# A change to a kernel

A Trainium2 kernel in Tile for eight cores. Each change is traced through the code before it is run; then its result is given, and at the end why.

## The inputs

From the reference program:

~~~python
kernel_name = 'mk_seq_postln_d1_jaxref_r4_de4dec'
~~~

The reference program's inputs, by name, type and shape, before any split over the cores:

~~~text
L0_attn_x: bfloat16 [2, 2048, 256]
L0_attn_Wq: bfloat16 [256, 256]
L0_attn_bq: bfloat16 [256]
L0_attn_Wk: bfloat16 [256, 256]
L0_attn_bk: bfloat16 [256]
L0_attn_Wv: bfloat16 [256, 256]
L0_attn_bv: bfloat16 [256]
L0_attn_Wo: bfloat16 [256, 256]
L0_attn_bo: bfloat16 [256]
L0_ffn_gate_w: bfloat16 [8, 256]
L0_ffn_wg: bfloat16 [8, 128, 256]
L0_ffn_wu: bfloat16 [8, 128, 256]
L0_ffn_wd: bfloat16 [8, 256, 128]
L0_ffn_sg: bfloat16 [128, 256]
L0_ffn_su: bfloat16 [128, 256]
L0_ffn_sd: bfloat16 [256, 128]
~~~

## The kernel

This version passes the check below.

~~~python
import ml_dtypes
import numpy as np
import concourse.bass as bass
from concourse import mybir
BF = mybir.dt.bfloat16
F32 = mybir.dt.float32
ACT = mybir.ActivationFunctionType
ALU = mybir.AluOpType
AX = mybir.AxisListType
S = 2048
NQ = 512
DH = 16
EPS = 1e-5
def input_shard_spec():
    return {"L0_attn_x": ("core_a", None, None)}
def _tables():
    t = np.arange(S, dtype=np.float64)
    inv = 1.0 / 10000.0 ** (np.arange(0, DH, 2, dtype=np.float64) / DH)
    fr = np.repeat(t[:, None] * inv[None, :], 2, axis=-1)
    base = (np.arange(0, DH, 2, dtype=np.float64) + 0.4 * DH) / (1.4 * DH)
    power = (t - S // 2) / 512.0
    sc = base[None, :] ** power[:, None]
    sc = np.concatenate((sc, sc), axis=-1)
    cos, sin = np.cos(fr), np.sin(fr)
    qc, qs = cos * sc / 16.0, sin * sc / 16.0
    kc, ks = cos / sc, sin / sc
    bf = ml_dtypes.bfloat16
    kt = np.zeros((128, 4, 2, 512), np.float32)
    qt = np.zeros((8, 128, 2, NQ), np.float32)
    for p in range(128):
        d = p % 16
        kt[p, :, 0], kt[p, :, 1] = kc[:, d].reshape(4, 512), ks[:, d].reshape(4, 512)
        for core in range(8):
            c = core % 4
            qt[core, p, 0], qt[core, p, 1] = qc[c::4, d], qs[c::4, d]
    rot = np.zeros((128, 128), np.float32)
    for h in range(8):
        for d in range(16):
            j = 16 * h + d
            if d % 2 == 0:
                rot[j + 1, j] = -1.0
            else:
                rot[j - 1, j] = 1.0
    mask = np.ones((8, 128, 128), np.float32)
    for core in range(8):
        for i in range(32):
            mask[core, min(128, 4 * i + core % 4 + 1) :, i] = 0.0
    rows = np.zeros((128, 8), np.float32)
    for p in range(128):
        rows[p, p // 16] = 1.0
    hm = np.repeat(rows[:, :, None], 128, axis=2).reshape(128, 1024)
    cst = np.concatenate([np.eye(128), rot], axis=1)
    return (kt.astype(bf), qt.astype(bf), mask.astype(bf), cst.astype(bf), hm.astype(bf))
def kernel(tc, ins, outs):
    nc = tc.nc
    out = outs[0]
    kt_np, qt_np, mask_np, cst_np, rows_np = _tables()
    kt_d = nc.inline_tensor(kt_np, name="rope_k")
    qt_d = nc.inline_tensor(qt_np, name="rope_q")
    mask_d = nc.inline_tensor(mask_np, name="cmask")
    cst_d = nc.inline_tensor(cst_np, name="cst")
    rows_d = nc.inline_tensor(rows_np, name="rowsel")
    x = ins["L0_attn_x"]
    pid = nc.sync.partition_id()
    with tc.sbuf_pool(name="res", bufs=1) as res, tc.sbuf_pool(name="work", bufs=2) as wk, tc.psum_pool(
        name="ps_s", bufs=2
    ) as ps_s, tc.psum_pool(name="ps_o", bufs=1) as ps_o, tc.psum_pool(name="ps_m", bufs=3) as ps_m:
        def T(shape, name, dt=BF):
            return res.tile(shape, dt, name=name)
        def W(shape, name, dt=BF, bufs=2):
            return wk.tile(shape, dt, name=name, tag=name, bufs=bufs)
        def M(shape, dt=F32):
            return ps_m.tile(shape, dt, name="mps", tag="mps")
        cst = T([128, 256], "cst_sb")
        ident = cst[:, 0:128]
        x_sb = [T([128, 4, 256], f"x_sb{n}") for n in range(4)]
        xq = [T([128, 256], f"xq{j}") for j in range(4)]
        wsb = [T([128, 2, 256], f"w{i}") for i in range(4)]
        ktab = [T([128, 2, 512], f"ktab{n}") for n in range(4)]
        qtab = [T([128, 2, 128], "qtab0"), T([128, 2, 384], "qtab1")]
        cmask = T([128, 128], "cmask_sb")
        hmask = T([128, 8, 128], "hmask_sb")
        bcol = T([128, 6], "bcol")
        brow = T([1, 256], "brow")
        gw = T([8, 256], "gw")
        wgu = T([128, 2, 9, 256], "wgu")
        wdn = T([128, 2, 9, 128], "wdn")
        xv = x[0].rearrange("(n k p) d -> n p k d", p=128, k=4)
        xo = x[0].rearrange("(j p c) d -> j p c d", p=128, c=4)
        wnames = ["L0_attn_Wq", "L0_attn_Wv", "L0_attn_Wk", "L0_attn_Wo"]
        wv = [ins[n][:, :].rearrange("(k p) d -> p k d", p=128) for n in wnames]
        def load_xq(j):
            nc.sync.dma_start(out=xq[j][:], in_=xo[j][:, bass.ds(pid % 4, 1), :].rearrange("p c d -> p (c d)"))
        qd = qt_d[bass.ds(pid, 1)].rearrange("a p c q -> p (a c) q")
        nc.scalar.dma_start(out=cst[:], in_=cst_d[:])
        nc.scalar.dma_start(out=wsb[1][:], in_=wv[1])
        nc.sync.dma_start(out=x_sb[0][:], in_=xv[0])
        nc.scalar.dma_start(out=wsb[0][:], in_=wv[0])
        with nc.allow_non_contiguous_dma("bias columns"):
            for i, n in enumerate(["L0_attn_bq", "L0_attn_bv", "L0_attn_bk"]):
                nc.gpsimd.dma_start(out=bcol[:, 2 * i : 2 * i + 2], in_=ins[n][:].rearrange("(k p) -> p k", p=128))
        nc.scalar.dma_start(out=ktab[0][:], in_=kt_d[:, 0])
        load_xq(0)
        nc.sync.dma_start(out=qtab[0][:], in_=qd[:, :, 0:128])
        nc.scalar.dma_start(out=hmask[:].rearrange("p h q -> p (h q)"), in_=rows_d[:])
        nc.sync.dma_start(out=cmask[:], in_=mask_d[bass.ds(pid, 1)].rearrange("a p q -> p (a q)"))
        nc.sync.dma_start(out=wsb[2][:], in_=wv[2])
        for j in range(1, 4):
            load_xq(j)
        nc.sync.dma_start(out=qtab[1][:], in_=qd[:, :, 128:512])
        nc.sync.dma_start(out=x_sb[1][:], in_=xv[1])
        nc.sync.dma_start(out=ktab[1][:], in_=kt_d[:, 1])
        nc.sync.dma_start(out=wsb[3][:], in_=wv[3])
        nc.sync.dma_start(out=brow[:], in_=ins["L0_attn_bo"][:].rearrange("(o d) -> o d", o=1))
        nc.sync.dma_start(out=wgu[:, 0, 0:8], in_=ins["L0_ffn_wg"][:, :, :].rearrange("e f d -> f e d"))
        nc.sync.dma_start(out=wgu[:, 1, 0:8], in_=ins["L0_ffn_wu"][:, :, :].rearrange("e f d -> f e d"))
        nc.sync.dma_start(out=wgu[:, 0, 8], in_=ins["L0_ffn_sg"][:, :])
        nc.sync.dma_start(out=wgu[:, 1, 8], in_=ins["L0_ffn_su"][:, :])
        for dc in range(2):
            nc.sync.dma_start(out=wdn[:, dc, 0:8], in_=ins["L0_ffn_wd"][:, 128 * dc : 128 * dc + 128, :].rearrange("e p f -> p e f"))
            nc.sync.dma_start(out=wdn[:, dc, 8], in_=ins["L0_ffn_sd"][128 * dc : 128 * dc + 128, :])
        nc.sync.dma_start(out=gw[:], in_=ins["L0_ffn_gate_w"][:, :])
        for n in range(2, 4):
            nc.sync.dma_start(out=x_sb[n][:], in_=xv[n])
            nc.sync.dma_start(out=ktab[n][:], in_=kt_d[:, n])
        warm = T([1, 1], "warm", F32)
        nc.vector.memset(warm[:], 0.0)
        nc.scalar.activation(out=warm[:], in_=warm[:], func=ACT.Exp)
        ones = T([1, 128], "ones")
        nc.vector.memset(ones[:], 1.0)
        mhalf = T([128, 1], "mhalf", F32)
        nc.vector.memset(mhalf[:], -0.5)
        vaug = [T([128, 4, 16, 17], f"vaug{n}") for n in range(4)]
        for n in range(4):
            nc.gpsimd.memset(vaug[n][:, :, :, 16:17], 1.0)
        pz = [[T([128, 4, 128], f"pz{r}{i}") for i in range(4)] for r in range(1, 4)]
        for r in range(1, 4):
            for i in range(4):
                nc.gpsimd.memset(pz[r - 1][i][:, :, 0 : 32 * r], 0.0)
        wqk = [[T([128, 2, 256], f"wqk{i}{dc}") for dc in range(2)] for i in range(2)]
        bias = T([128, 2, 4], "bias", F32)
        def prep_w(i, dc, eng):
            ps = M([128, 512])
            for P in range(2):
                nc.tensor.matmul(
                    ps[:, 256 * P : 256 * P + 256], lhsT=wsb[i][:, P, 128 * dc : 128 * dc + 128], rhs=cst[:], start=True, stop=True
                )
            eng(out=wqk[i][dc][:], in_=ps[:].rearrange("p (a b) -> p a b", a=2))
        def prep_bias():
            bps = M([128, 8])
            for r in range(2):
                nc.tensor.matmul(bps[:, 4 * r : 4 * r + 4], lhsT=cst[:, 128 * r : 128 * r + 128], rhs=bcol[:, 0:4], start=True, stop=True)
            nc.vector.tensor_copy(out=bias[:].rearrange("p a b -> p (a b)"), in_=bps[:])
        wvT = T([128, 2, 256], "wvT")
        woT = T([128, 2, 256], "woT")
        def prep_wT(src, dst, eng):
            ps = M([128, 2, 256], BF)
            for dc in range(2):
                for P in range(2):
                    nc.tensor.transpose(ps[:, dc, 128 * P : 128 * P + 128], src[:, P, 128 * dc : 128 * dc + 128], ident)
            eng(out=dst[:], in_=ps[:])
        xT = [T([128, 2, 512], f"xT{n}") for n in range(4)]
        def make_xT(n, eng):
            ps = M([128, 2, 512], BF)
            for j in range(4):
                for dc in range(2):
                    nc.tensor.transpose(ps[:, dc, 128 * j : 128 * j + 128], x_sb[n][:, j, 128 * dc : 128 * dc + 128], ident)
            eng(out=xT[n][:], in_=ps[:])
        xqT = [T([128, 2, 128], "xqT0"), T([128, 2, 384], "xqT1")]
        def make_xqT(g, eng):
            js = [0] if g == 0 else [1, 2, 3]
            ps = M([128, 2, 128 * len(js)], BF)
            for a, j in enumerate(js):
                for dc in range(2):
                    nc.tensor.transpose(ps[:, dc, 128 * a : 128 * a + 128], xq[j][:, 128 * dc : 128 * dc + 128], ident)
            eng(out=xqT[g][:], in_=ps[:])
        kp = [[T([128, 512], f"k{P}{n}") for n in range(4)] for P in range(2)]
        qm = [[T([128, 8, 128], f"qm{P}{j}") for j in range(4)] for P in range(2)]
        def rope_mm(i, P, r, src, n):
            ps = M([128, n])
            for dc in range(2):
                nc.tensor.matmul(ps[:], lhsT=wqk[i][dc][:, P, 128 * r : 128 * r + 128], rhs=src[:, dc], start=dc == 0, stop=dc == 1)
            return ps
        def rope_mul(i, P, r, ps, tab, n):
            tt = W([128, n], f"rt{r}_{n}")
            nc.vector.scalar_tensor_tensor(
                out=tt[:], in0=ps[:], scalar=bias[:, r, 2 * i + P : 2 * i + P + 1], in1=tab[:, r], op0=ALU.add, op1=ALU.mult
            )
            return tt
        def make_k(P, n, add_eng):
            a = rope_mul(1, P, 0, rope_mm(1, P, 0, xT[n], 512), ktab[n], 512)
            b = rope_mul(1, P, 1, rope_mm(1, P, 1, xT[n], 512), ktab[n], 512)
            add_eng.tensor_tensor(out=kp[P][n][:], in0=a[:], in1=b[:], op=ALU.add)
        def make_q(P, g):
            n = 128 if g == 0 else 384
            a = rope_mul(0, P, 0, rope_mm(0, P, 0, xqT[g], n), qtab[g], n)
            b = rope_mul(0, P, 1, rope_mm(0, P, 1, xqT[g], n), qtab[g], n)
            q = W([128, n], f"qrot{n}")
            nc.vector.tensor_tensor(out=q[:], in0=a[:], in1=b[:], op=ALU.add)
            return q
        def mask_q(P, g, q, js):
            for j in js:
                src = q[:] if g == 0 else q[:, 128 * (j - 1) : 128 * j]
                nc.vector.tensor_tensor(out=qm[P][j][:], in0=src.unsqueeze(1).to_broadcast([128, 8, 128]), in1=hmask[:], op=ALU.mult)
        def make_v(n, k2):
            ps = M([128, 2, 256])
            for j in range(2):
                kt = 2 * k2 + j
                for dc in range(2):
                    nc.tensor.matmul(ps[:, j], lhsT=xT[n][:, dc, 128 * kt : 128 * kt + 128], rhs=wvT[:, dc], start=dc == 0, stop=dc == 1)
            nc.vector.tensor_copy(out=vaug[n][:, 2 * k2 : 2 * k2 + 2, :, 0:16], in_=ps[:].rearrange("p j (h d) -> p j h d", d=16))
        dve, act, pool = nc.vector, nc.scalar, nc.gpsimd
        prep_w(1, 0, dve.tensor_copy)
        prep_w(1, 1, act.copy)
        prep_bias()
        make_xT(0, act.copy)
        prep_w(0, 0, dve.tensor_copy)
        prep_w(0, 1, dve.tensor_copy)
        make_xqT(0, act.copy)
        make_k(0, 0, dve)
        mask_q(0, 0, make_q(0, 0), [0])
        make_k(1, 0, dve)
        mask_q(1, 0, make_q(1, 0), [0])
        prep_wT(wsb[2], wvT, act.copy)
        make_v(0, 0)
        make_v(0, 1)
        wguT = [T([128, 2, 2, 128], f"wguT{e}") for e in range(9)]
        wdT = [T([128, 256], f"wdT{e}") for e in range(9)]
        gT = T([128, 2, 8], "gT")
        xqb = [T([128, 256], f"xqb{j}", F32) for j in range(4)]
        bkb = T([128, 2, 128], "bkb")
        def prep_gu(e):
            ps = M([128, 4, 128], BF)
            for w in range(2):
                for dc in range(2):
                    nc.tensor.transpose(ps[:, 2 * w + dc], wgu[:, w, e, 128 * dc : 128 * dc + 128], ident)
            nc.vector.tensor_copy(out=wguT[e][:], in_=ps[:].rearrange("p (w c) f -> p w c f", w=2))
        def prep_d(e):
            ps = M([128, 2, 128], BF)
            for dc in range(2):
                nc.tensor.transpose(ps[:, dc], wdn[:, dc, e], ident)
            nc.vector.tensor_scalar(out=wdT[e][:], in0=ps[:].rearrange("p a b -> p (a b)"), scalar1=0.5, scalar2=None, op0=ALU.mult)
        def prep_gate():
            ps = M([128, 2, 8], BF)
            for dc in range(2):
                nc.tensor.transpose(ps[:, dc], gw[:, 128 * dc : 128 * dc + 128], ident[0:8, 0:8])
            nc.vector.tensor_copy(out=gT[:], in_=ps[:])
        def prep_rb():
            ps = M([128, 256])
            for dc in range(2):
                nc.tensor.matmul(ps[:], lhsT=bkb[:, dc], rhs=woT[:, dc], start=dc == 0, stop=False)
            nc.tensor.matmul(ps[:], lhsT=ones[:], rhs=brow[:], start=False, stop=True)
            for j in range(4):
                nc.vector.tensor_tensor(out=xqb[j][:], in0=ps[:], in1=xq[j][:], op=ALU.add)
        def prep_bkb():
            for dc in range(2):
                nc.gpsimd.tensor_copy(out=bkb[:, dc], in_=bcol[:, 4 + dc : 5 + dc].to_broadcast([128, 128]))
        done = set()
        def bg_prep():
            make_xqT(1, dve.tensor_copy)
            yield
            qs = []
            for P in range(2):
                qs.append(make_q(P, 1))
                yield
                mask_q(P, 1, qs[P], [1])
                yield
            done.add("q1")
            make_xT(1, dve.tensor_copy)
            yield
            for P in range(2):
                make_k(P, 1, pool)
                yield
            for k2 in range(2):
                make_v(1, k2)
                yield
            done.add("kv1")
            mask_q(0, 1, qs[0], [2])
            mask_q(1, 1, qs[1], [2])
            yield
            prep_wT(wsb[3], woT, dve.tensor_copy)
            prep_bkb()
            yield
            mask_q(0, 1, qs[0], [3])
            mask_q(1, 1, qs[1], [3])
            yield
            prep_rb()
            yield
            done.add("wo")
            prep_gate()
            for e in range(9):
                prep_gu(e)
                yield
            for e in range(9):
                prep_d(e)
                if e % 2:
                    yield
            done.add("moe")
            for n in range(2, 4):
                make_xT(n, dve.tensor_copy)
                yield
                for P in range(2):
                    make_k(P, n, pool)
                    yield
                for k2 in range(2):
                    make_v(n, k2)
                    yield
                done.add(f"kv{n}")
        fin = [T([128, 256], f"fin{j}") for j in range(4)]
        every = [T([128, 8, 256], f"every{j}") for j in range(4)]
        x1 = [T([128, 256], f"x1_{j}", F32) for j in range(4)]
        def ln_stats(src):
            st = W([128, 6], "lnst", F32)
            nc.vector.bn_stats(out=st[:], in_=src)
            mv = W([128, 2], "lnmv", F32)
            nc.vector.bn_aggr(out=mv[:], in_=st[:])
            rs = W([128, 1], "lnrs", F32)
            nc.gpsimd.tensor_scalar(out=mv[:, 1:2], in0=mv[:, 1:2], scalar1=EPS, scalar2=None, op0=ALU.add)
            nc.gpsimd.tensor_tensor(out=rs[:], in0=mv[:, 1:2], in1=mhalf[:], op=ALU.pow)
            return mv, rs
        def post(j, o, cc, recv):
            rec = W([128, 16, 1], "rec", F32)
            nc.vector.reciprocal(out=rec[:], in_=o[:, :, 16:17])
            att = W([128, 256], "att")
            nc.vector.tensor_tensor(
                out=att[:].rearrange("p (h d) -> p h d", d=16), in0=o[:, :, 0:16], in1=rec[:].to_broadcast([128, 16, 16]), op=ALU.mult
            )
            yield "o"
            while "wo" not in done:
                yield
            ps = M([128, 2, 128], BF)
            for dc in range(2):
                nc.tensor.transpose(ps[:, dc], att[:, 128 * dc : 128 * dc + 128], ident)
            aT = W([128, 2, 128], "aT")
            nc.vector.tensor_copy(out=aT[:], in_=ps[:])
            yield
            ps = M([128, 256])
            for dc in range(2):
                nc.tensor.matmul(ps[:], lhsT=aT[:, dc], rhs=woT[:, dc], start=dc == 0, stop=dc == 1)
            pre = W([128, 256], "pre", F32)
            nc.vector.tensor_tensor(out=pre[:], in0=ps[:], in1=xqb[j][:], op=ALU.add)
            mv, rs = ln_stats(pre[:])
            yield
            x1b = W([128, 256], "x1b")
            nc.vector.tensor_scalar(out=x1b[:], in0=pre[:], scalar1=mv[:, 0:1], scalar2=rs[:], op0=ALU.subtract, op1=ALU.mult)
            nc.gpsimd.tensor_scalar(out=x1[j][:], in0=pre[:], scalar1=mv[:, 0:1], scalar2=rs[:], op0=ALU.subtract, op1=ALU.mult)
            yield
            yield
            ps = M([128, 2, 128], BF)
            for dc in range(2):
                nc.tensor.transpose(ps[:, dc], x1b[:, 128 * dc : 128 * dc + 128], ident)
            x1T = W([128, 2, 128], "x1T")
            nc.vector.tensor_copy(out=x1T[:], in_=ps[:])
            yield
            while "moe" not in done:
                yield
            lg = M([128, 8])
            for dc in range(2):
                nc.tensor.matmul(lg[:], lhsT=x1T[:, dc], rhs=gT[:, dc], start=dc == 0, stop=dc == 1)
            nmx = W([128, 1], "nmx", F32)
            nc.vector.tensor_reduce(out=nmx[:], in_=lg[:], axis=AX.X, op=ALU.max, negate=True)
            ex = W([128, 8], "ex", F32)
            sm = W([128, 1], "sm", F32)
            nc.scalar.activation(out=ex[:], in_=lg[:], func=ACT.Exp, bias=nmx[:], accum_out=sm[:])
            yield
            rc = W([128, 1], "rc", F32)
            nc.vector.reciprocal(out=rc[:], in_=sm[:])
            m8 = W([128, 8], "m8", F32)
            nc.vector.max(out=m8[:], in_=ex[:])
            kq = W([128, 8], "kq", F32)
            nc.vector.scalar_tensor_tensor(out=kq[:], in0=ex[:], scalar=m8[:, 1:2], in1=ex[:], op0=ALU.is_ge, op1=ALU.mult)
            cw = W([128, 8], "cw")
            nc.vector.tensor_scalar(out=cw[:], in0=kq[:], scalar1=rc[:], scalar2=None, op0=ALU.mult)
            yield
            cbs = W([128, 8, 128], "cbs")
            hs = W([128, 9, 128], "hs")
            def gu(e0):
                es = list(range(e0, min(9, e0 + 2)))
                ps = M([128, len(es), 2, 128])
                for a, e in enumerate(es):
                    for w in range(2):
                        for dc in range(2):
                            nc.tensor.matmul(ps[:, a, w], lhsT=wguT[e][:, w, dc], rhs=x1T[:, dc], start=dc == 0, stop=dc == 1)
                th = W([128, len(es), 128], f"th{len(es)}")
                nc.scalar.activation(out=th[:], in_=ps[:, :, 0], func=ACT.Tanh, scale=0.5)
                return ps, th, es
            def gu2(ps, th, es):
                sg = W([128, len(es), 128], f"sg{len(es)}")
                nc.vector.scalar_tensor_tensor(out=sg[:], in0=th[:], scalar=1.0, in1=ps[:, :, 0], op0=ALU.add, op1=ALU.mult)
                if es[0] == 8:
                    nc.vector.tensor_tensor(out=hs[:, 8:9], in0=ps[:, :, 1], in1=sg[:], op=ALU.mult)
                else:
                    h = W([128, 2, 128], "h")
                    nc.vector.tensor_tensor(out=h[:], in0=ps[:, :, 1], in1=sg[:], op=ALU.mult)
                    nc.gpsimd.tensor_tensor(out=hs[:, es[0] : es[0] + 2], in0=h[:], in1=cbs[:, es[0] : es[0] + 2], op=ALU.mult)
            def cb(q):
                ps = M([128, 4, 128])
                for a in range(4):
                    e = 4 * q + a
                    nc.tensor.matmul(ps[:, a], lhsT=cw[:, e : e + 1].to_broadcast([128, 128]), rhs=ident, start=True, stop=True)
                nc.vector.tensor_copy(out=cbs[:, 4 * q : 4 * q + 4], in_=ps[:])
            g = gu(8)
            yield
            gu2(*g)
            for e0 in range(0, 8, 2):
                if e0 % 4 == 0:
                    cb(e0 // 4)
                    yield
                g = gu(e0)
                yield
                gu2(*g)
            yield
            ps = M([128, 256])
            order = [8, 0, 1, 2, 3, 4, 5, 6, 7]
            for e in order:
                nc.tensor.matmul(ps[:], lhsT=hs[:, e], rhs=wdT[e][:], start=e == 8, stop=e == 7)
            pre2 = W([128, 256], "pre2", F32)
            nc.vector.tensor_tensor(out=pre2[:], in0=ps[:], in1=x1[j][:], op=ALU.add)
            mv, rs = ln_stats(pre2[:])
            yield
            nc.vector.tensor_scalar(out=fin[j][:], in0=pre2[:], scalar1=mv[:, 0:1], scalar2=rs[:], op0=ALU.subtract, op1=ALU.mult)
            inc = cc.remote_dma_broadcast_einops(every[j][:], fin[j][:], remote_sem=recv, repeat="R p f -> S p R f")
            for _ in range(9):
                yield
            cc.wait_inc(recv, inc, acquire=[every[j][:]])
            for b in range(2):
                nc.sync.dma_start(
                    out=out[b, 512 * j : 512 * j + 512, :].rearrange("(p c) d -> p (c d)", c=4),
                    in_=every[j][:, 4 * b : 4 * b + 4].rearrange("p c d -> p (c d)"),
                )
        def units(j):
            res_ = []
            for m in range(j):
                for P in range(2):
                    for v in range(2):
                        for kk in range(4):
                            res_.append([(P, v, 4 * m + kk, 0, 0)])
            for P in range(2):
                for v in range(2):
                    res_.append([(P, v, 4 * j, 0, 0)])
                    res_.append([(P, v, 4 * j + 1, 1, 0), (P, v, 4 * j + 3, 3, 384)])
            for P in range(2):
                res_.append([(P, 0, 4 * j + 2, 2, 0), (P, 1, 4 * j + 2, 2, 256)])
            return res_
        pzi = [0, 0, 0]
        def qk(j, pair):
            s = ps_s.tile([128, 2, 512], F32, name="s", tag="s")
            for u, unit in enumerate(pair):
                for i, (P, v, kt, r, c0) in enumerate(unit):
                    n = 128 - 32 * r
                    nc.tensor.matmul(
                        s[:, u, c0 : c0 + 4 * n], lhsT=kp[P][kt // 4][:, 128 * (kt % 4) : 128 * (kt % 4) + 128],
                        rhs=qm[P][j][:, 4 * v : 4 * v + 4, 32 * r : 128], start=i == 0, stop=i == len(unit) - 1, skip_group_check=True,
                    )
            pt = W([128, 2, 512], "pt", bufs=5)
            nc.scalar.activation(out=pt[:], in_=s[:], func=ACT.Exp)
            return pt
        def mask_pt(j, pair, pt):
            segs = []
            for u, unit in enumerate(pair):
                for P, v, kt, r, c0 in unit:
                    n = 128 - 32 * r
                    src = pt[:, u, c0 : c0 + 4 * n].rearrange("p (h q) -> p h q", h=4)
                    if kt // 4 == j:
                        if r == 0:
                            nc.gpsimd.tensor_tensor(
                                out=src[:, :, 0:32], in0=src[:, :, 0:32], in1=cmask[:, 0:32].unsqueeze(1).to_broadcast([128, 4, 32]), op=ALU.mult
                            )
                        else:
                            dst = pz[r - 1][pzi[r - 1] % 4]
                            pzi[r - 1] += 1
                            eng = nc.gpsimd if r == 3 else nc.vector
                            eng.tensor_tensor(
                                out=dst[:, :, 32 * r : 128], in0=src, in1=cmask[:, 0:n].unsqueeze(1).to_broadcast([128, 4, n]), op=ALU.mult
                            )
                            src = dst[:]
                    segs.append((P, v, kt, src))
            return segs
        def av(o, segs, first, last):
            for i, (P, v, kt, src) in enumerate(segs):
                for h in range(4):
                    hd = 8 * P + 4 * v + h
                    nc.tensor.matmul(
                        o[:, hd], lhsT=src[:, h], rhs=vaug[kt // 4][:, kt % 4, hd], start=first and i == 0 and h == 0,
                        stop=last and i == len(segs) - 1 and h == 3, skip_group_check=True,
                    )
        with tc.collective(replica_groups=[list(range(8))], shared_outs=[e[:] for e in every], sems=4) as cc:
            steps = []
            for j in range(4):
                us = units(j)
                for a in range(0, len(us), 2):
                    steps.append((j, us[a : a + 2], a == 0, a + 2 >= len(us)))
            prep = bg_prep()
            posts = []
            o_t = {}
            pend = []
            def run_av():
                j, first, last, segs = pend.pop(0)
                if first:
                    o_t[j] = ps_o.tile([128, 16, 17], F32, name="o", tag="o")
                av(o_t[j], segs, first, last)
                if last:
                    g = post(j, o_t[j], cc, cc.sems[j])
                    next(g)
                    posts.append(g)
            def pump(gens):
                for g in list(gens):
                    try:
                        next(g)
                    except StopIteration:
                        gens.remove(g)
            preps = [prep]
            for k, (j, pair, first, last) in enumerate(steps):
                if first and j >= 1:
                    while "q1" not in done:
                        pump(preps)
                if pair[0][0][2] // 4 == j and j >= 1:
                    while f"kv{j}" not in done:
                        pump(preps)
                pt = qk(j, pair)
                segs = mask_pt(j, pair, pt)
                pend.append((j, first, last, segs))
                if len(pend) > 2:
                    run_av()
                pump(preps)
                pump(posts)
            while pend:
                run_av()
            while posts:
                pump(posts)
~~~

## The check

Each version is built for the chip and then run in the instruction-level simulator with its race detector on. The run must end, and the outputs must be finite and agree with the reference within bounds. A version can fail by a data race, a semaphore race, a deadlock, NaN or inf, wrong values, a read of memory that it has not written, or a refusal by the build. The simulator fills memory that was never written with NaN and refuses most reads of bytes that still belong to an earlier tile. Tile gives a tile its slot at its first write; tiles of one tag take their slots in the order in which the code first writes them, while other ready work may be reordered; a deadlock over slots is found when the kernel is built.

## Change 1, to the kernel above

~~~diff
--- before.py
+++ after.py
@@ -12,7 +12,8 @@
 DH = 16
 EPS = 1e-5
 def input_shard_spec():
-    return {"L0_attn_x": ("core_a", None, None)}
+    by_core = (("core_a", "core_b", "hbm"), None, None)
+    return {"L0_attn_x": ("core_a", None, None), "L0_ffn_wg": by_core, "L0_ffn_wu": by_core, "L0_ffn_wd": by_core}
 def _tables():
     t = np.arange(S, dtype=np.float64)
     inv = 1.0 / 10000.0 ** (np.arange(0, DH, 2, dtype=np.float64) / DH)
@@ -83,8 +84,7 @@
         bcol = T([128, 6], "bcol")
         brow = T([1, 256], "brow")
         gw = T([8, 256], "gw")
-        wgu = T([128, 2, 9, 256], "wgu")
-        wdn = T([128, 2, 9, 128], "wdn")
+        wmoe = [T([128, 3, 2, 128], f"wmoe{i}") for i in range(2)]
         xv = x[0].rearrange("(n k p) d -> n p k d", p=128, k=4)
         xo = x[0].rearrange("(j p c) d -> j p c d", p=128, c=4)
         wnames = ["L0_attn_Wq", "L0_attn_Wv", "L0_attn_Wk", "L0_attn_Wo"]
@@ -92,33 +92,31 @@
         def load_xq(j):
             nc.sync.dma_start(out=xq[j][:], in_=xo[j][:, bass.ds(pid % 4, 1), :].rearrange("p c d -> p (c d)"))
         qd = qt_d[bass.ds(pid, 1)].rearrange("a p c q -> p (a c) q")
+        nc.sync.dma_start(out=x_sb[0][:], in_=xv[0])
         nc.scalar.dma_start(out=cst[:], in_=cst_d[:])
         nc.scalar.dma_start(out=wsb[1][:], in_=wv[1])
-        nc.sync.dma_start(out=x_sb[0][:], in_=xv[0])
-        nc.scalar.dma_start(out=wsb[0][:], in_=wv[0])
+        nc.sync.dma_start(out=wsb[0][:], in_=wv[0])
         with nc.allow_non_contiguous_dma("bias columns"):
             for i, n in enumerate(["L0_attn_bq", "L0_attn_bv", "L0_attn_bk"]):
                 nc.gpsimd.dma_start(out=bcol[:, 2 * i : 2 * i + 2], in_=ins[n][:].rearrange("(k p) -> p k", p=128))
-        nc.scalar.dma_start(out=ktab[0][:], in_=kt_d[:, 0])
         load_xq(0)
+        nc.sync.dma_start(out=ktab[0][:], in_=kt_d[:, 0])
         nc.sync.dma_start(out=qtab[0][:], in_=qd[:, :, 0:128])
-        nc.scalar.dma_start(out=hmask[:].rearrange("p h q -> p (h q)"), in_=rows_d[:])
+        nc.sync.dma_start(out=hmask[:].rearrange("p h q -> p (h q)"), in_=rows_d[:])
         nc.sync.dma_start(out=cmask[:], in_=mask_d[bass.ds(pid, 1)].rearrange("a p q -> p (a q)"))
         nc.sync.dma_start(out=wsb[2][:], in_=wv[2])
         for j in range(1, 4):
             load_xq(j)
         nc.sync.dma_start(out=qtab[1][:], in_=qd[:, :, 128:512])
+        srcs = [[ins["L0_ffn_wg"][0], ins["L0_ffn_wu"][0], ins["L0_ffn_wd"][0]], [ins["L0_ffn_sg"][:, :], ins["L0_ffn_su"][:, :], ins["L0_ffn_sd"][:, :]]]
+        for i in range(2):
+            for k in range(2):
+                nc.sync.dma_start(out=wmoe[i][:, k], in_=srcs[i][k].rearrange("f (c d) -> f c d", c=2))
+            nc.sync.dma_start(out=wmoe[i][:, 2], in_=srcs[i][2].rearrange("(c p) f -> p c f", p=128))
         nc.sync.dma_start(out=x_sb[1][:], in_=xv[1])
         nc.sync.dma_start(out=ktab[1][:], in_=kt_d[:, 1])
         nc.sync.dma_start(out=wsb[3][:], in_=wv[3])
         nc.sync.dma_start(out=brow[:], in_=ins["L0_attn_bo"][:].rearrange("(o d) -> o d", o=1))
-        nc.sync.dma_start(out=wgu[:, 0, 0:8], in_=ins["L0_ffn_wg"][:, :, :].rearrange("e f d -> f e d"))
-        nc.sync.dma_start(out=wgu[:, 1, 0:8], in_=ins["L0_ffn_wu"][:, :, :].rearrange("e f d -> f e d"))
-        nc.sync.dma_start(out=wgu[:, 0, 8], in_=ins["L0_ffn_sg"][:, :])
-        nc.sync.dma_start(out=wgu[:, 1, 8], in_=ins["L0_ffn_su"][:, :])
-        for dc in range(2):
-            nc.sync.dma_start(out=wdn[:, dc, 0:8], in_=ins["L0_ffn_wd"][:, 128 * dc : 128 * dc + 128, :].rearrange("e p f -> p e f"))
-            nc.sync.dma_start(out=wdn[:, dc, 8], in_=ins["L0_ffn_sd"][128 * dc : 128 * dc + 128, :])
         nc.sync.dma_start(out=gw[:], in_=ins["L0_ffn_gate_w"][:, :])
         for n in range(2, 4):
             nc.sync.dma_start(out=x_sb[n][:], in_=xv[n])
@@ -139,13 +137,14 @@
                 nc.gpsimd.memset(pz[r - 1][i][:, :, 0 : 32 * r], 0.0)
         wqk = [[T([128, 2, 256], f"wqk{i}{dc}") for dc in range(2)] for i in range(2)]
         bias = T([128, 2, 4], "bias", F32)
-        def prep_w(i, dc, eng):
-            ps = M([128, 512])
+        def B2():
+            return ps_s.tile([128, 2, 512], F32, name="s", tag="s")
+        def prep_w(i, dc, ps, eng):
             for P in range(2):
                 nc.tensor.matmul(
                     ps[:, 256 * P : 256 * P + 256], lhsT=wsb[i][:, P, 128 * dc : 128 * dc + 128], rhs=cst[:], start=True, stop=True
                 )
-            eng(out=wqk[i][dc][:], in_=ps[:].rearrange("p (a b) -> p a b", a=2))
+            eng(out=wqk[i][dc][:], in_=ps.rearrange("p (a b) -> p a b", a=2))
         def prep_bias():
             bps = M([128, 8])
             for r in range(2):
@@ -160,12 +159,14 @@
                     nc.tensor.transpose(ps[:, dc, 128 * P : 128 * P + 128], src[:, P, 128 * dc : 128 * dc + 128], ident)
             eng(out=dst[:], in_=ps[:])
         xT = [T([128, 2, 512], f"xT{n}") for n in range(4)]
-        def make_xT(n, eng):
-            ps = M([128, 2, 512], BF)
-            for j in range(4):
-                for dc in range(2):
-                    nc.tensor.transpose(ps[:, dc, 128 * j : 128 * j + 128], x_sb[n][:, j, 128 * dc : 128 * dc + 128], ident)
-            eng(out=xT[n][:], in_=ps[:])
+        def make_xT(n, engs):
+            for hf, eng in enumerate(engs):
+                w = 4 // len(engs)
+                ps = M([128, 2, 128 * w], BF)
+                for jj in range(w):
+                    for dc in range(2):
+                        nc.tensor.transpose(ps[:, dc, 128 * jj : 128 * jj + 128], x_sb[n][:, w * hf + jj, 128 * dc : 128 * dc + 128], ident)
+                eng(out=xT[n][:, :, 128 * w * hf : 128 * w * hf + 128 * w], in_=ps[:])
         xqT = [T([128, 2, 128], "xqT0"), T([128, 2, 384], "xqT1")]
         def make_xqT(g, eng):
             js = [0] if g == 0 else [1, 2, 3]
@@ -176,27 +177,34 @@
             eng(out=xqT[g][:], in_=ps[:])
         kp = [[T([128, 512], f"k{P}{n}") for n in range(4)] for P in range(2)]
         qm = [[T([128, 8, 128], f"qm{P}{j}") for j in range(4)] for P in range(2)]
-        def rope_mm(i, P, r, src, n):
-            ps = M([128, n])
-            for dc in range(2):
-                nc.tensor.matmul(ps[:], lhsT=wqk[i][dc][:, P, 128 * r : 128 * r + 128], rhs=src[:, dc], start=dc == 0, stop=dc == 1)
+        def rope_mm(i, P, r, src, ps):
+            for dc in range(2):
+                nc.tensor.matmul(ps, lhsT=wqk[i][dc][:, P, 128 * r : 128 * r + 128], rhs=src[:, dc], start=dc == 0, stop=dc == 1)
             return ps
-        def rope_mul(i, P, r, ps, tab, n):
+        def rope_mul(i, P, r, ps, tab, n, via_act):
             tt = W([128, n], f"rt{r}_{n}")
-            nc.vector.scalar_tensor_tensor(
-                out=tt[:], in0=ps[:], scalar=bias[:, r, 2 * i + P : 2 * i + P + 1], in1=tab[:, r], op0=ALU.add, op1=ALU.mult
-            )
+            bb = bias[:, r, 2 * i + P : 2 * i + P + 1]
+            if via_act:
+                pb = W([128, n], f"rb{r}_{n}")
+                nc.scalar.activation(out=pb[:], in_=ps, func=ACT.Identity, bias=bb)
+                nc.vector.tensor_tensor(out=tt[:], in0=pb[:], in1=tab[:, r], op=ALU.mult)
+            else:
+                nc.vector.scalar_tensor_tensor(out=tt[:], in0=ps, scalar=bb, in1=tab[:, r], op0=ALU.add, op1=ALU.mult)
             return tt
-        def make_k(P, n, add_eng):
-            a = rope_mul(1, P, 0, rope_mm(1, P, 0, xT[n], 512), ktab[n], 512)
-            b = rope_mul(1, P, 1, rope_mm(1, P, 1, xT[n], 512), ktab[n], 512)
-            add_eng.tensor_tensor(out=kp[P][n][:], in0=a[:], in1=b[:], op=ALU.add)
-        def make_q(P, g):
+        def rope(i, P, src, tab, n, dst, via_act=False, add_eng=None, big=False):
+            if big:
+                two = B2()
+                pss = [two[:, r, 0:n] for r in range(2)]
+            else:
+                pss = [M([128, n])[:] for r in range(2)]
+            t = [rope_mul(i, P, r, rope_mm(i, P, r, src, pss[r]), tab, n, via_act) for r in range(2)]
+            (add_eng or nc.vector).tensor_tensor(out=dst, in0=t[0][:], in1=t[1][:], op=ALU.add)
+        def make_k(P, n, **kw):
+            rope(1, P, xT[n], ktab[n], 512, kp[P][n][:], **kw)
+        def make_q(P, g, **kw):
             n = 128 if g == 0 else 384
-            a = rope_mul(0, P, 0, rope_mm(0, P, 0, xqT[g], n), qtab[g], n)
-            b = rope_mul(0, P, 1, rope_mm(0, P, 1, xqT[g], n), qtab[g], n)
             q = W([128, n], f"qrot{n}")
-            nc.vector.tensor_tensor(out=q[:], in0=a[:], in1=b[:], op=ALU.add)
+            rope(0, P, xqT[g], qtab[g], n, q[:], **kw)
             return q
         def mask_q(P, g, q, js):
             for j in js:
@@ -210,36 +218,43 @@
                     nc.tensor.matmul(ps[:, j], lhsT=xT[n][:, dc, 128 * kt : 128 * kt + 128], rhs=wvT[:, dc], start=dc == 0, stop=dc == 1)
             nc.vector.tensor_copy(out=vaug[n][:, 2 * k2 : 2 * k2 + 2, :, 0:16], in_=ps[:].rearrange("p j (h d) -> p j h d", d=16))
         dve, act, pool = nc.vector, nc.scalar, nc.gpsimd
-        prep_w(1, 0, dve.tensor_copy)
-        prep_w(1, 1, act.copy)
+        wt = B2()
+        prep_w(1, 0, wt[:, 0], dve.tensor_copy)
+        prep_w(1, 1, wt[:, 1], act.copy)
+        make_xT(0, [act.copy, dve.tensor_copy])
         prep_bias()
-        make_xT(0, act.copy)
-        prep_w(0, 0, dve.tensor_copy)
-        prep_w(0, 1, dve.tensor_copy)
+        wt = B2()
+        prep_w(0, 0, wt[:, 0], dve.tensor_copy)
+        prep_w(0, 1, wt[:, 1], act.copy)
         make_xqT(0, act.copy)
-        make_k(0, 0, dve)
-        mask_q(0, 0, make_q(0, 0), [0])
-        make_k(1, 0, dve)
-        mask_q(1, 0, make_q(1, 0), [0])
+        make_k(0, 0, via_act=True, big=True)
+        mask_q(0, 0, make_q(0, 0, via_act=True, big=True), [0])
+        make_k(1, 0, via_act=True, big=True)
+        mask_q(1, 0, make_q(1, 0, via_act=True, big=True), [0])
         prep_wT(wsb[2], wvT, act.copy)
         make_v(0, 0)
         make_v(0, 1)
-        wguT = [T([128, 2, 2, 128], f"wguT{e}") for e in range(9)]
-        wdT = [T([128, 256], f"wdT{e}") for e in range(9)]
+        wown = T([128, 768], "wown")
+        wsh = T([128, 768], "wsh")
+        wall = T([128, 8, 768], "wall")
         gT = T([128, 2, 8], "gT")
+        def w_gu(e, w, dc):
+            t = wsh[:] if e == 8 else wall[:, e]
+            return t[:, 256 * w + 128 * dc : 256 * w + 128 * dc + 128]
+        def w_d(e):
+            t = wsh[:] if e == 8 else wall[:, e]
+            return t[:, 512:768]
         xqb = [T([128, 256], f"xqb{j}", F32) for j in range(4)]
         bkb = T([128, 2, 128], "bkb")
-        def prep_gu(e):
-            ps = M([128, 4, 128], BF)
-            for w in range(2):
+        def prep_moe(i, dst):
+            ps = M([128, 6, 128], BF)
+            for k in range(3):
                 for dc in range(2):
-                    nc.tensor.transpose(ps[:, 2 * w + dc], wgu[:, w, e, 128 * dc : 128 * dc + 128], ident)
-            nc.vector.tensor_copy(out=wguT[e][:], in_=ps[:].rearrange("p (w c) f -> p w c f", w=2))
-        def prep_d(e):
-            ps = M([128, 2, 128], BF)
-            for dc in range(2):
-                nc.tensor.transpose(ps[:, dc], wdn[:, dc, e], ident)
-            nc.vector.tensor_scalar(out=wdT[e][:], in0=ps[:].rearrange("p a b -> p (a b)"), scalar1=0.5, scalar2=None, op0=ALU.mult)
+                    nc.tensor.transpose(ps[:, 2 * k + dc], wmoe[i][:, k, dc], ident)
+            nc.vector.tensor_scalar(
+                out=dst[:, 512:768], in0=ps[:, 4:6].rearrange("p a b -> p (a b)"), scalar1=0.5, scalar2=None, op0=ALU.mult
+            )
+            nc.vector.tensor_copy(out=dst[:, 0:512], in_=ps[:, 0:4].rearrange("p a b -> p (a b)"))
         def prep_gate():
             ps = M([128, 2, 8], BF)
             for dc in range(2):
@@ -256,8 +271,10 @@
             for dc in range(2):
                 nc.gpsimd.tensor_copy(out=bkb[:, dc], in_=bcol[:, 4 + dc : 5 + dc].to_broadcast([128, 128]))
         done = set()
-        def bg_prep():
+        def bg_prep(cc):
             make_xqT(1, dve.tensor_copy)
+            prep_moe(0, wown)
+            inc = cc.remote_dma_broadcast_einops(wall[:], wown[:], remote_sem=cc.sems[4], repeat="R p f -> S p R f")
             yield
             qs = []
             for P in range(2):
@@ -266,41 +283,35 @@
                 mask_q(P, 1, qs[P], [1])
                 yield
             done.add("q1")
-            make_xT(1, dve.tensor_copy)
+            make_xT(1, [dve.tensor_copy])
             yield
             for P in range(2):
-                make_k(P, 1, pool)
+                make_k(P, 1)
                 yield
             for k2 in range(2):
                 make_v(1, k2)
                 yield
             done.add("kv1")
-            mask_q(0, 1, qs[0], [2])
-            mask_q(1, 1, qs[1], [2])
-            yield
             prep_wT(wsb[3], woT, dve.tensor_copy)
             prep_bkb()
             yield
-            mask_q(0, 1, qs[0], [3])
-            mask_q(1, 1, qs[1], [3])
-            yield
             prep_rb()
-            yield
             done.add("wo")
+            yield
             prep_gate()
-            for e in range(9):
-                prep_gu(e)
-                yield
-            for e in range(9):
-                prep_d(e)
-                if e % 2:
+            prep_moe(1, wsh)
+            cc.wait_inc(cc.sems[4], inc, acquire=[wall[:]])
+            done.add("moe")
+            yield
+            for j in range(2, 4):
+                for P in range(2):
+                    mask_q(P, 1, qs[P], [j])
                     yield
-            done.add("moe")
             for n in range(2, 4):
-                make_xT(n, dve.tensor_copy)
+                make_xT(n, [dve.tensor_copy])
                 yield
                 for P in range(2):
-                    make_k(P, n, pool)
+                    make_k(P, n)
                     yield
                 for k2 in range(2):
                     make_v(n, k2)
@@ -315,8 +326,7 @@
             mv = W([128, 2], "lnmv", F32)
             nc.vector.bn_aggr(out=mv[:], in_=st[:])
             rs = W([128, 1], "lnrs", F32)
-            nc.gpsimd.tensor_scalar(out=mv[:, 1:2], in0=mv[:, 1:2], scalar1=EPS, scalar2=None, op0=ALU.add)
-            nc.gpsimd.tensor_tensor(out=rs[:], in0=mv[:, 1:2], in1=mhalf[:], op=ALU.pow)
+            nc.gpsimd.tensor_scalar(out=rs[:], in0=mv[:, 1:2], scalar1=EPS, scalar2=-0.5, op0=ALU.add, op1=ALU.pow)
             return mv, rs
         def post(j, o, cc, recv):
             rec = W([128, 16, 1], "rec", F32)
@@ -372,16 +382,16 @@
             cw = W([128, 8], "cw")
             nc.vector.tensor_scalar(out=cw[:], in0=kq[:], scalar1=rc[:], scalar2=None, op0=ALU.mult)
             yield
+            last = j == 3
             cbs = W([128, 8, 128], "cbs")
             hs = W([128, 9, 128], "hs")
-            def gu(e0):
+            def gu(e0, ps):
                 es = list(range(e0, min(9, e0 + 2)))
-                ps = M([128, len(es), 2, 128])
                 for a, e in enumerate(es):
                     for w in range(2):
                         for dc in range(2):
-                            nc.tensor.matmul(ps[:, a, w], lhsT=wguT[e][:, w, dc], rhs=x1T[:, dc], start=dc == 0, stop=dc == 1)
-                th = W([128, len(es), 128], f"th{len(es)}")
+                            nc.tensor.matmul(ps[:, a, w], lhsT=w_gu(e, w, dc), rhs=x1T[:, dc], start=dc == 0, stop=dc == 1)
+                th = W([128, len(es), 128], f"th{len(es)}", bufs=4)
                 nc.scalar.activation(out=th[:], in_=ps[:, :, 0], func=ACT.Tanh, scale=0.5)
                 return ps, th, es
             def gu2(ps, th, es):
@@ -392,28 +402,40 @@
                 else:
                     h = W([128, 2, 128], "h")
                     nc.vector.tensor_tensor(out=h[:], in0=ps[:, :, 1], in1=sg[:], op=ALU.mult)
-                    nc.gpsimd.tensor_tensor(out=hs[:, es[0] : es[0] + 2], in0=h[:], in1=cbs[:, es[0] : es[0] + 2], op=ALU.mult)
+                    eng = nc.vector if last and es[0] >= 4 else nc.gpsimd
+                    eng.tensor_tensor(out=hs[:, es[0] : es[0] + 2], in0=h[:], in1=cbs[:, es[0] : es[0] + 2], op=ALU.mult)
             def cb(q):
                 ps = M([128, 4, 128])
                 for a in range(4):
                     e = 4 * q + a
                     nc.tensor.matmul(ps[:, a], lhsT=cw[:, e : e + 1].to_broadcast([128, 128]), rhs=ident, start=True, stop=True)
-                nc.vector.tensor_copy(out=cbs[:, 4 * q : 4 * q + 4], in_=ps[:])
-            g = gu(8)
-            yield
-            gu2(*g)
-            for e0 in range(0, 8, 2):
-                if e0 % 4 == 0:
-                    cb(e0 // 4)
+                (nc.scalar.copy if last else nc.vector.tensor_copy)(out=cbs[:, 4 * q : 4 * q + 4], in_=ps[:])
+            if last:
+                gs = [gu(8, M([128, 1, 2, 128])[:])]
+                for e2 in range(2):
+                    two = B2()
+                    for k in range(2):
+                        gs.append(gu(4 * e2 + 2 * k, two[:, k].rearrange("p (a w f) -> p a w f", a=2, w=2)))
+                cb(0)
+                cb(1)
+                for g in gs:
+                    gu2(*g)
+            else:
+                g = gu(8, M([128, 1, 2, 128])[:])
+                yield
+                gu2(*g)
+                for e0 in range(0, 8, 2):
+                    if e0 % 4 == 0:
+                        cb(e0 // 4)
+                        yield
+                    g = gu(e0, M([128, 2, 2, 128])[:])
                     yield
-                g = gu(e0)
-                yield
-                gu2(*g)
-            yield
+                    gu2(*g)
+                yield
             ps = M([128, 256])
             order = [8, 0, 1, 2, 3, 4, 5, 6, 7]
             for e in order:
-                nc.tensor.matmul(ps[:], lhsT=hs[:, e], rhs=wdT[e][:], start=e == 8, stop=e == 7)
+                nc.tensor.matmul(ps[:], lhsT=hs[:, e], rhs=w_d(e), start=e == 8, stop=e == 7)
             pre2 = W([128, 256], "pre2", F32)
             nc.vector.tensor_tensor(out=pre2[:], in0=ps[:], in1=x1[j][:], op=ALU.add)
             mv, rs = ln_stats(pre2[:])
@@ -424,7 +446,7 @@
                 yield
             cc.wait_inc(recv, inc, acquire=[every[j][:]])
             for b in range(2):
-                nc.sync.dma_start(
+                (nc.scalar if last and b else nc.sync).dma_start(
                     out=out[b, 512 * j : 512 * j + 512, :].rearrange("(p c) d -> p (c d)", c=4),
                     in_=every[j][:, 4 * b : 4 * b + 4].rearrange("p c d -> p (c d)"),
                 )
@@ -484,13 +506,13 @@
                         o[:, hd], lhsT=src[:, h], rhs=vaug[kt // 4][:, kt % 4, hd], start=first and i == 0 and h == 0,
                         stop=last and i == len(segs) - 1 and h == 3, skip_group_check=True,
                     )
-        with tc.collective(replica_groups=[list(range(8))], shared_outs=[e[:] for e in every], sems=4) as cc:
+        with tc.collective(replica_groups=[list(range(8))], shared_outs=[e[:] for e in every] + [wall[:]], sems=5) as cc:
             steps = []
             for j in range(4):
                 us = units(j)
                 for a in range(0, len(us), 2):
                     steps.append((j, us[a : a + 2], a == 0, a + 2 >= len(us)))
-            prep = bg_prep()
+            prep = bg_prep(cc)
             posts = []
             o_t = {}
             pend = []
@@ -512,7 +534,7 @@
             preps = [prep]
             for k, (j, pair, first, last) in enumerate(steps):
                 if first and j >= 1:
-                    while "q1" not in done:
+                    while ("q1" if j == 1 else "kv1") not in done:
                         pump(preps)
                 if pair[0][0][2] // 4 == j and j >= 1:
                     while f"kv{j}" not in done:
@@ -522,8 +544,9 @@
                 pend.append((j, first, last, segs))
                 if len(pend) > 2:
                     run_av()
-                pump(preps)
                 pump(posts)
+                if k < 18 or k % 2:
+                    pump(preps)
             while pend:
                 run_av()
             while posts:
~~~

### Trace

1. The diff, hunk by hunk.
- `input_shard_spec`: wg, wu and wd are sharded on axis 0 by `("core_a", "core_b", "hbm")`.
- Loads: `wgu` and `wdn` go; `wmoe[0..1]`, each [128,3,2,128] bf16, arrive; several loads move from scalar to sync.
- `B2()`: a two-bank tile of tag `s`. `prep_w` and the tile-0 rope now use it.
- `make_xT` takes a list of engines; `rope` gains `via_act` with tags `rb{r}_{n}`.
- `wown`, `wsh` and `wall` [128,8,768] replace `wguT` and `wdT`; `prep_moe` transposes six blocks.
- `bg_prep(cc)`: early broadcast on `cc.sems[4]`, later wait, reordered stages.
- `ln_stats`: one fused gpsimd `tensor_scalar`.
- `post`: a separate path for j == 3, `th` with bufs=4, the second output on scalar.
- Collective: `wall` shared, sems=5. Main loop: gate `kv1` for j > 1, posts pumped first, preps halved from k = 18.

2. Expert layout. `ins["L0_ffn_wg"][0]` is [128,256]; `"f (c d) -> f c d"` gives chunk c = columns 128c on, as the old `128 * dc` slice did. `"(c p) f -> p c f"` on wd gives rows 128c+p, as before. In `prep_moe`, `ps[:, 2 * k + dc]` puts wg at blocks 0,1, wu at 2,3, wd at 4,5. `dst[:, 0:512]` therefore holds w=0 at 0..255 and w=1 at 256..511, which `256 * w + 128 * dc` reads. `dst[:, 512:768]` is wd.T times 0.5, which `w_d` reads. The PSUM tile is 6*128*2 = 1536 bytes, within a bank.

3. Does slot R of `wall` hold expert R? The broadcast `"R p f -> S p R f"` is the one that `every` uses, where ranks 4b..4b+3 belong to batch b. With x sharded by `core_a`, `core_a` is thus the major part of the rank, and the tuple lists it first. The relative order of `core_b` and `hbm` is not printed; a listing from major to minor fits. This remains a small open risk.

4. Is `wall` read before arrival? `prep_moe(0, wown)` precedes the send in the code, so the send depends on both writes of `wown`. `cc.wait_inc(cc.sems[4], inc, acquire=[wall[:]])` precedes `done.add("moe")`, and every `w_gu` follows `while "moe" not in done`. `sems=5` gives indices 0 to 4; index 4 has one send round and one wait, and `recv` uses 0 to 3. `wall` has no local writer and is in `shared_outs`. Each core sends before its `cc.wait_inc`, so a circle of cores is unlikely.

5. Do the moved `mask_q` calls still precede `qk`? Steps per j number 8j+5: 5, 13, 21, 29, so k starts at 0, 5, 18, 39 and ends at 67. Pump contents of `bg_prep`: 1 xqT and send; 2–5 make_q and mask j=1; 6 adds `q1`, xT1; 7–10 k and v of tile 1; 11 adds `kv1`; 12 `prep_rb` and `wo`; 13 `moe`; 14, 15 mask j=2; 16, 17 mask j=3; 18–22 tile 2; 23 adds `kv2`; 23–27 tile 3; 28 adds `kv3`.

6. Running it: k=0..4 give five pumps; k=5 finds no `q1` and pumps a sixth. After step k the count is k+2, so 19 after k=17. The gate at k=18 asks only for `kv1`, but pumps 14 and 15 have already written `qm[P][2]`, and 16 and 17 have written `qm[P][3]`. The weak gate does no harm.

7. From k=18 only odd k pump: before k=34, the first diagonal step of j=2, eight more give 27, so `kv2` is present. Pump 28 falls at k=35. For j=3, m=2 tiles come later still, and the explicit `kv3` gate is met.

8. `qs` lives from pumps 2 and 4 until 17. `qrot384` has bufs=2 and is made exactly twice, so no later tile displaces either.

9. PSUM space: `s` 2x2 banks, `o` one, `mps` three, eight in all. `wt[:, 0]` and `wt[:, 1]` are separate banks, so the DVE and ACT copies do not share one. `big` rope puts r=0 and r=1 in separate banks, each with its own `start=dc == 0`. Startup asks for six `s` tiles in turn, each read by its own rope or copy before later ones, with no dependence on a later tile.

10. Could `rope` without `big` block three `mps` slots? It takes two, each with its reader emitted at once. A `gu` tile is held over a yield, making three at most among held tiles. Do two posts hold `gu` tiles together? Post 0 starts at k=6, waits for `wo` (pump 12, k=10), writes aT at k=11, `cw` at 17, `gu(8)` at 18, its last `gu2` at 25. Post 1 starts at k=19 and reaches `gu(8)` at 26. They do not overlap.

11. The last path holds one `mps` tile from `gu(8)`, two `s` tiles, one `th1` and four `th2`; `cb(0)` and `cb(1)` use the other two `mps` slots. `th2` has bufs=4, exactly enough if no other post holds one. Post 2 starts at k=40 and finishes on its 26th pump, at k=65; post 3 starts only in the drain after k=67. So all four slots and both `s` slots are free. ACT order is five tanh, then two copies; none needs a `gu2`.

12. `two[:, k].rearrange("p (a w f) -> ...", a=2, w=2)` gives f=128. Groups within a bank run one after another; a `start` clears bits, not data, as the Trainium skill's PSUM page states, so finished groups survive. `cbs` is written for all eight before `gu2` reads it; DVE for experts 4 to 7 reads SBUF only.

13. Engine legality: `activation(Identity, bias=bb)` reads PSUM on ScalarE with a [128,1] fp32 bias; `tensor_tensor` then reads two SBUF tiles. The extra bf16 rounding affects key tile 0 and query block 0, of the size of the `rt` rounding already there. gpsimd `tensor_scalar` add then pow touches SBUF only, and the immediate -0.5 equals `mhalf`. `bn_aggr` output is no longer overwritten in place.

14. SBUF: removed 9216+4608+9216+4608 = 27648 bytes; added 3072+1536+1536+12288 = 18432, `rb` 5120, `th` 1536. The total falls.

15. Moved loads: `x_sb[0]`, `ktab[0]`, `hmask` and `wsb[0]` keep their writers. `make_xT(0, ...)` halves write columns 0..255 and 256..511, covering `xT[0]`. The scalar output DMA reads `every[3]` after the `wait_inc`.

16. Weighing: no fault on the printed lines. The riskiest new access is the remote fill of `wall`, closed by the acquire before `done.add("moe")`; the order of shard axes against rank is the remaining doubt, and would show as wrong values. The forecast is a pass.

Verdict before the run: it passes the check (chance of passing: 83 in 100).

### Result

The version was refused by the build.

~~~text
AssertionError: tensor_scalar on nc.gpsimd: op0=add and op1=pow must each be one of bypass, add, subtract, mult, max, min, is_equal, is_gt, is_ge, is_le, is_lt, the Pool engine's TENSOR_SCALAR op set (neuron-cc: NCC_IXCG966 "Instruction engine check failed (Pool)"; a bit-vector op pair is a Vector-engine-only form there, NCC_IBIR766). not_equal and the bit-vector ops run on nc.vector.tensor_scalar; divide, pow, mod and abs_max on neither engine's tensor_scalar
~~~

## Trying a fix

The message refuses a tensor_scalar on nc.gpsimd whose op0 is add and whose op1 is pow: pow is not in the Pool engine's TENSOR_SCALAR op set, and the text adds that pow runs on neither engine's tensor_scalar. The only such call is in `ln_stats`, where the change fused two instructions into `nc.gpsimd.tensor_scalar(out=rs[:], ..., scalar2=-0.5, op0=ALU.add, op1=ALU.pow)`. Step 13 of the trace took the fused form for legal because its arithmetic equals that of `mhalf`. The kernel before the change did the add with a `tensor_scalar` and the power with a `tensor_tensor` against `mhalf`, and was built. A repair has to take pow out of tensor_scalar; moving the call to nc.vector would be refused too. The `mhalf` tile and its memset are still there, so the two-instruction form needs nothing else. No other printed tensor_scalar names pow, and the other gpsimd one uses subtract and mult, both allowed.

~~~diff
--- before.py
+++ after.py
@@ -327,5 +327,6 @@
             nc.vector.bn_aggr(out=mv[:], in_=st[:])
             rs = W([128, 1], "lnrs", F32)
-            nc.gpsimd.tensor_scalar(out=rs[:], in0=mv[:, 1:2], scalar1=EPS, scalar2=-0.5, op0=ALU.add, op1=ALU.pow)
+            nc.gpsimd.tensor_scalar(out=mv[:, 1:2], in0=mv[:, 1:2], scalar1=EPS, scalar2=None, op0=ALU.add)
+            nc.gpsimd.tensor_tensor(out=rs[:], in0=mv[:, 1:2], in1=mhalf[:], op=ALU.pow)
             return mv, rs
         def post(j, o, cc, recv):
~~~

The patched lines are those that the passing kernel was built with, so the refusal should go. They add no tile, since `mhalf` was never removed, and the eight PSUM banks stay as counted. What the build stopped before could still show: the order of `core_a`, `core_b` and `hbm` against rank, the early remote fill of `wall`, or slots in the last post. The trace found these sound or only slightly doubtful, so a pass is the likelier result. Chance of passing: 77 in 100.

The patched version passed the check.

The run confirms that the two-instruction form is built and that the rest of change 1 meets the check; it was not run on a chip. The patch cures the fault for the check and adds no ordering beyond the earlier form's. It gives up the fusion: two Pool instructions, and variance plus EPS again overwrites `mv[:, 1:2]`. The printed code shows no other place to mend.

## Why change 1 failed

Legality on gpsimd is judged for each instruction and each op: both ops of a `tensor_scalar` must belong to Pool's TENSOR_SCALAR set. The rule comes from the message. The refusal falls on the instruction itself, so operands, timing and data play no part. Before the change the power was a `tensor_tensor`, a different instruction with its exponent in a tile, and that form protected it.

On a chip. The build refuses this version, so no program exists and nothing reaches a chip.

The trace in hindsight. Step 13 went wrong: "gpsimd `tensor_scalar` add then pow touches SBUF only, and the immediate -0.5 equals `mhalf`." It checked the memory and the value, and left unasked whether an op accepted in Pool's `tensor_tensor` is accepted in its `tensor_scalar`. Step 16's "no fault on the printed lines" and its forecast of a pass inherit that error.

The printed code gave a warning. The passing kernel filled a [128, 1] tile with `nc.vector.memset(mhalf[:], -0.5)` solely to feed `pow` through `tensor_tensor`, although a second scalar slot stood free in the line above. The change left that memset with no reader. That made the instruction form the open question, though the exact set needed the builder's rule.

The doubt in step 3 about shard order did not come true: the patched version keeps the same spec and passes. The step and pump counts of steps 5 to 7 and the bytes of step 14 hold on recount.

To carry over. When a change adds a `tensor_scalar`, or alters its ops or its engine, check each of `op0` and `op1` against the op set of that instruction on that engine. By the message, `pow` is in neither gpsimd's nor vector's `tensor_scalar`, and its acceptance in gpsimd's `tensor_tensor` does not carry over.
